# A change to a kernel

A Trainium2 kernel in raw Bass. Each change is traced through the code before it is run; then its result is given, and at the end why.

## The inputs

From the reference program:

~~~python
kernel_name = 'mk_gnn_preln_d2_gnn_r8_460af6'
~~~

The reference program's inputs, by name, type and shape:

~~~text
x: float32 [1250, 512]
src: int32 [21250]
dst: int32 [21250]
node_vec1: float32 [1250, 1]
L0_gnn_f_w1: float32 [64, 16]
L0_gnn_f_b1: float32 [16]
L0_gnn_f_w2: float32 [16, 16]
L0_gnn_f_b2: float32 [16]
L0_gnn_s1_w: float32 [4, 16, 512]
L0_gnn_s1_b: float32 [4, 512]
L0_gnn_b1_w: float32 [4, 16, 512]
L0_gnn_b1_b: float32 [4, 512]
L0_gnn_wq: float32 [4, 512, 512]
L0_gnn_bq: float32 [4, 512]
L0_gnn_wk: float32 [4, 512, 512]
L0_gnn_bk: float32 [4, 512]
L0_gnn_wv: float32 [4, 512, 512]
L0_gnn_bv: float32 [4, 512]
L0_gnn_wo: float32 [4, 512, 512]
L0_gnn_bo: float32 [4, 512]
L0_gnn_s2_w: float32 [4, 16, 512]
L0_gnn_s2_b: float32 [4, 512]
L0_gnn_b2_w: float32 [4, 16, 512]
L0_gnn_b2_b: float32 [4, 512]
L0_gnn_m_w1: float32 [4, 512, 512]
L0_gnn_m_b1: float32 [4, 512]
L0_gnn_m_w2: float32 [4, 512, 512]
L0_gnn_m_b2: float32 [4, 512]
L1_gnn_W1: float32 [512, 512]
L1_gnn_b1: float32 [512]
L1_gnn_W2: float32 [512, 512]
L1_gnn_b2: float32 [512]
~~~

## The kernel

This version passes the check below. Parts that the changes do not touch are left out, as marked.

~~~python
from contextlib import ExitStack
import concourse.bass as bass
from concourse import mybir
ALU = mybir.AluOpType
ACT = mybir.ActivationFunctionType
F32 = mybir.dt.float32
F32R = mybir.dt.float32r
F16 = mybir.dt.float16
BF16 = mybir.dt.bfloat16
I32 = mybir.dt.int32
U32 = mybir.dt.uint32
AX_X = mybir.AxisListType.X
N = 1250
# ... lines 14 to 16 left out
H = 4
# ... lines 18 to 20 left out
T = 125
NT = N // T
W = 2 * T
NC = NT // 2
KD = D // 128
EC = E // T
TRIO = 3
ECP = EC + TRIO
KC = 96
UNITS = 2 * H
# ... lines 31 to 35 left out
FLOOR = 1e30
MAGIC = 1.5 * 2.0 ** 23
COLS = [(0, 512), (512, 1024), (1024, N)]
PIECES = [(0, 4), (4, 8), (8, NT)]
AHEAD = 2
AHEAD_OF = "sb y yT yTp zC v_e ct ct_t ct_e ttr Te zB k_e Tp q_st qg wa vt".split()
# ... lines 42 to 44 left out
def build(nc, x, src, dst, node_vec1, f_w1, f_b1, f_w2, f_b2, s1_w, s1_b, b1_w, b1_b, wq, bq, wk, bk, wv, bv,
# ... lines 46 to 49 left out
    with ExitStack() as ctx:
# ... lines 51 to 58 left out
        def sb(name, shape, dt=F32):
# ... lines 60 to 67 left out
        kT = place("kT", [128, 2, KD, N], F32R, r_kv)
# ... lines 69 to 71 left out
        P = pbuf[:, :].rearrange("p (b n) -> p b n", b=2)
# ... lines 73 to 79 left out
        bt = place("bt", [T, 2, N], F32, r_bt)
# ... lines 81 to 93 left out
        SB = place("SB", [T, N], F32, r_sb)
# ... lines 95 to 102 left out
        qg = place("qg", [128, 2, KD, W], F32R, r_qg)
# ... lines 104 to 200 left out
        b_rows = [in_wm(f"b_rows{i}", [T, N]) for i in range(2)]
        early3 = packer(r_qg, r_qg + 2 * 4 * KD * W)
        xsum = early3("xsum", [T, NT])
        xsq = early3("xsq", [T, NT])
        nmean = early3("nmean", [T, NT])
        squares = early3("squares", [T, 2, D])
        fw1 = early("fw1", [2 * NFREQ, C])
        fw2 = early("fw2", [C, C])
        fb = early("fb", [C, 2])
        freq_i = early("freq_i", [2 * NFREQ, 1], I32)
        freq = early("freq", [2 * NFREQ, 1])
        offs = early("offs", [2 * NFREQ, 1])
        brow = early("brow", [3 * L * KD + KD, 128])
        low_i = early("low_i", [128, NT + 1], I32)
        low = early("low", [128, NT + 1])
        mm_ = early("mm_", [128, 2, 6])
        cand = early("cand", [128, 2, 2 * NT])
        rel = early("rel", [128, 2, 2 * NT])
        red = early("red", [2 * NT, 1])
        rtab = early("rtab", [1, 6 * NT])
        tab = early("tab", [1, 3 * NT], I32)
        tab0 = early("tab0", [1, NT], I32)
        ps = ctx.enter_context(nc.psum_tensor("ps", [128, 8, 512], F32))
# ... lines 224 to 229 stand in the diff
        ps_q = ps[:, 6:8, :]
        CONSTS = 16
        EARLY_CONSTS = 8
        s = {}
        for name in ("x_ld edge_ld small_ld brow_ld ident consts edge_f edge_t edgeT brow_t cols emb_u emb_r emb_f emb emb_h "
                     "h1 cond_mm condT rm rel cand cand_t red red_t tab prefix tabi onehot0 onehot1 oh_used0 oh_used1 ct_mm ct ct_t ct_e "
                     "i_sum i_sq i_st c_ld0 c_ld1 bln bmask bdone bst_out0 bst_out1 cnt_out0 cnt_out1 condS0 condS lnhi lnS onesr "
                     "bn stats lnv r0 nw xn sb ysc y yTp yT condc "
                     "ldA ldLN ldO ldM ldM2 woh woS oTh q_mm q_e k_mm k_e v_mm v_e "
                     "lnz zb zm S ttr exp dmx rden P Tp Te PV oT wo_mm zB st0 st1 qg qgh q_st q_ld khi vt vhi Thi wa_hi wa wm_hi wmS yThi hhi hraw ldG "
                     "h_mm h_e o_mm zC ldB "
                     "g_cnt g_c6 g_c7 g_c8 g_c9 g_x zx g_xd g_nb g_eye g_H g_dg g_diag g_bc g_disb g_hs_mm g_hh g_hs g_ag g_agd g_agr g_agh "
                     "g_agT g_w2h g_w2 g_row g_tri g_wide g_gath g_h5 g_h5e g_b5 g_ft g_fin g_fz g_out z0 settled").split():
            s[name] = sem(name)
        block = ctx.enter_context(nc.Block())
        def rows(ap2):
            return ((0, LOW_ROWS), (LOW_ROWS, T))
        def settled(eng):
            eng.sem_inc(s["settled"], 1)
        @block.sync
        def _(sp):
            def move(to, of, name):
                for a, b in ((0, LOW_ROWS), (LOW_ROWS, T)):
# ... lines 253 to 292 left out
            def load_bias(g, u):
                for a, b in ((0, LOW_ROWS), (LOW_ROWS, T)):
                    start = g * W + u * T + a
                    view = bias_dram[bass.ds(start, b - a), :] if not isinstance(g, int) else bias_dram[start:start + b - a, :]
                    sp.dma_start(bt[a:b, u, :], view).then_inc(s[f"st{u}"], 16)
# ... lines 298 to 302 left out
            load_ln(0, s1_w, s1_b, b1_w, b1_b)
            by_tile = counts_dram.rearrange("(a p) m -> p a m", p=T)
            for t in range(NT):
                sp.wait_ge(s["ct_e"], AHEAD + 3 * (t + 1))
                move(by_tile[:, :, t * T:(t + 1) * T], cblk[t % 2], f"cnt_out{t % 2}")
            for i in range(2):
                sp.wait_ge(s[f"cnt_out{i}"], NT * 16)
            def load_counts(i):
                move(c_rows[i % 2], counts_dram[i * T:(i + 1) * T, :], f"c_ld{i % 2}")
            def bias_row(i):
                sp.wait_ge(s["bdone"], i + 1)
                move(bias_dram[i * T:(i + 1) * T, :], b_rows[i % 2], f"bst_out{i % 2}")
                if i + 2 < NT:
                    load_counts(i + 2)
            sp.wait_ge(s["wa"], AHEAD + 3)
            for i in range(2):
                load_counts(i)
            def load_x(tiles):
                for i in tiles:
                    move(xs[:, i, :] if i < 8 else ztmp[:, i - 8, :], x[i * T:(i + 1) * T, :], "g_x")
            def layer(l, last, first=False):
                for i, c in enumerate(PROJECTED[:-1]):
# ... lines 325 to 334 stand in the diff
                for u in range(2):
                    load_bias(0, u)
                sp.wait_ge(s["q_st"], AHEAD + 16 * (NC - 1) * (l + 1))
                settled(sp)
                load_output_biases(l)
                if first:
                    for t in (NT - 2, NT - 1):
                        bias_row(t)
                    for i in range(2):
                        sp.wait_ge(s[f"bst_out{i}"], NT * 16)
                    load_o(l)
                    load_m(l)
                with sp.Fori(0, NC - 1) as g:
                    G = l * NC + g
                    sp.wait_ge(s["qg"], AHEAD + H * (G + 1))
                    sp.dma_start(qc_flat, q_view(g + 1)).then_inc(s["q_ld"], 16)
                    for u in range(2):
                        sp.wait_ge(s["ttr"], AHEAD + (UNITS * G + UNITS - 1 + u))
                        load_bias(g + 1, u)
                sp.wait_ge(s["lnz"], l + 1)
                settled(sp)
                load_ln(l, s2_w, s2_b, b2_w, b2_b)
                sp.wait_ge(s["ttr"], AHEAD + UNITS * NC * (l + 1))
# ... lines 358 to 395 left out
        def _(pool):
# ... lines 397 to 456 left out
            def q_head(l, g_, h):
# ... lines 458 to 463 left out
                g.tensor_copy(qg[:, 0, h, :], qc[:, h, :]).then_inc(s["qgh"], 1)
                pool.wait_ge(s["qgh"], H * G + h + 1)
                settled(pool)
                g.tensor_tensor(qg[:, 1, h, :], qc[:, h, :], qg[:, 0, h, :].bitcast(F32), ALU.subtract).then_inc(s["qg"], 1)
            def v_split(l, n, us=range(2)):
                for u in us:
                    i = 2 * (l * NC + n) + u
                    pool.wait_ge(s["vt"], AHEAD + i + 1)
# ... lines 472 to 475 left out
                    g.tensor_tensor(vl, ztmp[:, u, :], vh.bitcast(F32), ALU.subtract).then_inc(s["v_e"], 1)
# ... lines 477 to 521 left out
            def layer(l, last):
# ... lines 523 to 528 left out
                for h in range(H):
                    pool.wait_ge(s["S"], UNITS * NC * l + 2 * h + 2)
# ... lines 531 to 534 left out
                with pool.Fori(1, NC - 1) as g_:
                    G = l * NC + g_
                    for h in range(H):
                        pool.wait_ge(s["S"], UNITS * G + 2 * h + 2)
# ... lines 539 to 541 left out
                pool.wait_ge(s["exp"], UNITS * NC * (l + 1) - 2)
# ... lines 543 to 586 left out
        def _(act):
            sc = nc.scalar
            def embedding():
                act.wait_ge(s["emb_f"], 1)
                sc.activation(embT[:, :], phr[:, :], ACT.Sin, scale=6.2831850).then_inc(s["emb"], 1)
            def h1_out(i):
                a, b = COLS[i]
# ... lines 594 to 596 left out
            def cond_out(i):
                a, b = COLS[i]
                act.wait_ge(s["cond_mm"], i + 1)
                sc.activation(condT[0:C, a:b], ps[0:C, 7, 0:b - a], ACT.Identity, bias=fb[:, 1:2]).then_inc(s["condT"], 1)
            def count_out(t):
# ... lines 602 to 604 left out
                sc.activation(ct[t % 2], psf[0:T, ACC[t % 2]:ACC[t % 2] + N], ACT.Copy, accum_out=deg[:, t:t + 1]).then_inc(s["ct"], 1)
# ... lines 606 to 612 left out
            def bias_halves(i):
                act.wait_ge(s[f"c_ld{i % 2}"], 32 * (i // 2 + 1))
                if i >= 2:
                    act.wait_ge(s[f"bst_out{i % 2}"], 32 * (i // 2))
                sc.activation(b_rows[i % 2][:, :], c_rows[i % 2][:, :], ACT.Ln, bias=ln_at[:, :]).then_inc(s["bln"], 1)
                act.wait_ge(s["bln"], i + 1)
                sc.activation(c_rows[i % 2][:, :], c_rows[i % 2][:, :], ACT.Relu, bias=big[:, :], scale=-BIG).then_inc(s["bmask"], 1)
# ... lines 620 to 623 left out
            def node_rsqrt():
                act.wait_ge(s["i_sq"], NT)
                sc.activation(dis_a[:, :], xsq[:, :], ACT.Ln, bias=eps[:, :], scale=1.0 / D).then_inc(s["i_st"], 1)
                act.wait_ge(s["i_st"], 2)
                sc.activation(dis0[:, :], dis_a[:, :], ACT.Exp, scale=-0.5).then_inc(s["i_st"], 1)
# ... lines 629 to 632 left out
            def node_squares(tiles):
                act.wait_ge(s["i_st"], 1)
                for t in tiles:
                    if t >= 2:
                        act.wait_ge(s["i_sq"], t - 1)
                    sc.activation(squares[:, t % 2, :], z[:, t, :], ACT.Square, bias=nmean[:, t:t + 1],
                                  accum_out=xsq[:, t:t + 1]).then_inc(s["i_sq"], 1)
            def cond_upper():
                act.wait_ge(s["condT"], 3)
                sc.activation(condS[0:C + 1, :], condT[:, :], ACT.Copy)
                sc.activation(condS[32:32 + C + 1, :], condT[:, :], ACT.Copy).then_inc(s["condS0"], 1)
            def node_relu():
                act.wait_ge(s["i_st"], 9)
                for t in range(NT):
                    sc.activation(z[:, t, :], z[:, t, :], ACT.Relu, bias=dis_b[:, t:t + 1], scale=dis[:, t:t + 1]).then_inc(s["z0"], 1)
            def rsqrt0(f):
                act.wait_ge(s["stats"], f + 1)
                sc.activation(lnv[:, :], mv[:, :, 1], ACT.Ln, bias=eps[:, :]).then_inc(s["lnv"], 1)
                act.wait_ge(s["lnv"], f + 1)
                sc.activation(r0[:, :], lnv[:, :], ACT.Exp, scale=-0.5).then_inc(s["r0"], 1)
            count_out(0)
            embedding()
            act.wait_ge(s["consts"], CONSTS)
            for t in range(1, NT):
                if 2 <= t <= 4:
# ... lines 658 to 664 stand in the diff
                    node_relu()
                if t == 8:
                    rsqrt0(0)
                if t == 7:
                    cond_upper()
                count_out(t)
# ... lines 671 to 678 stand in the diff
                f = 2 * NC * L + c
                act.wait_ge(s["g_nb"], c + 1)
                act.wait_ge(s["yTp"], AHEAD + 2 * f - 2)
                for u in range(2):
                    e = sc.activation((xn if c % 2 else y)[:, u, :], z[:, 2 * c + u, :], ACT.Relu, bias=nt_a[:, u:u + 1], scale=rstd[:, u:u + 1])
                e.then_inc(s["y"], 1)
            def yT_out(f, yT=yT):
                for a in range(2):
                    act.wait_ge(s["yTp"], AHEAD + 2 * f + a + 1)
                    sc.activation(yT[:, 0, 2 * a:2 * a + 2].rearrange("p k n -> p (k n)"), ps_yT[:, a, 0:2 * W],
                                  ACT.Copy).then_inc(s["yThi"], 1)
            def q_out(l, n):
                act.wait_ge(s["q_st"], AHEAD + 16 * (l * (NC - 1) + n))
                act.wait_ge(s["qg"], AHEAD + H * NC * l)
                for j in range(KD):
                    if j % 2 == 0:
                        act.wait_ge(s["q_mm"], KD * (l * NC + n) + j + 2)
                        settled(act)
                    sc.activation(qc[:, j, :], ps_q[:, j // 2, (j % 2) * W:(j % 2 + 1) * W], ACT.Identity,
                                  bias=cols[:, bass.ds(l * KD + j, 1)], scale=SCALE).then_inc(s["q_e"], 1)
            def k_out(l, n):
                c = PROJECTED[n]
                for j in range(KD):
# ... lines 702 to 704 left out
                    sc.activation(kT[:, 0, j, c * W:(c + 1) * W], ps_yT[:, j // 2, (j % 2) * W:(j % 2 + 1) * W], ACT.Identity,
# ... lines 706 to 716 left out
                act.wait_ge(s["wmS"], 2 * l + 2)
                sc.activation(wa[:, i, 0], wa_raw[:, i], ACT.Copy).then_inc(s["wa_hi"], 1)
            def split_m(l):
                act.wait_ge(s["ldM"], 16 * (l + 1))
                act.wait_ge(s["PV"], H * NC * (l + 1))
                sc.activation(wmS[:, 0, 0], wm[:, 2], ACT.Copy).then_inc(s["wm_hi"], 1)
                act.wait_ge(s["ldM2"], 16 * (l + 1))
                sc.activation(wmS[:, 1, 0], m2r[:, :, :], ACT.Copy).then_inc(s["wm_hi"], 1)
            def exp_unit(U, u, own=True):
                act.wait_ge(s["ttr"], AHEAD + U + 1)
                sc.activation(P[:, u, :], SB[:, :] if own else P[:, u, :], ACT.Exp, bias=nmx[:, u:u + 1], scale=-1.0,
                              accum_out=den[:, u:u + 1]).then_inc(s["exp"], 1)
            def turn_out(U, h, u):
                for i, (a, b) in enumerate(PIECES):
                    act.wait_ge(s["Tp"], AHEAD + 3 * U + i + 1)
                    sc.activation(PT[:, h % 2, 0, a:b, u * T:(u + 1) * T],
                                  ps_T[0:T, i, 0:(b - a) * T].rearrange("p (t n) -> p t n", n=T), ACT.Copy).then_inc(s["Thi"], 1)
            def attn_out(G, h):
                act.wait_ge(s["PV"], H * G + h + 1)
                sc.activation(outTg[:, h, :], ps_q[:, h % 2, 0:W], ACT.Copy).then_inc(s["oTh"], 1)
            def unit(G, k, last):
                turn_out(UNITS * G + k, k // 2, k % 2)
# ... lines 739 to 746 stand in the diff
            def attn_first(G):
                unit(G, 0, False)
                attn_out(G - 1, H - 1)
                unit(G, 1, False)
            def attn_rest(G):
                for k in range(2, UNITS):
                    unit(G, k, False)
                    if k % 2:
                        attn_out(G, k // 2 - 1)
            def attn_end(G, norm):
                U = UNITS * G
                for k in range(2, 5):
                    unit(G, k, True)
                    if k % 2:
                        attn_out(G, k // 2 - 1)
                turn_out(U + 5, 2, 1)
                attn_out(G, 1)
                turn_out(U + 6, 3, 0)
                exp_unit(U + 7, 1, False)
                rsqrt0(norm)
                attn_out(G, 2)
                turn_out(U + 7, 3, 1)
                attn_out(G, 3)
            def whole_out(t):
                act.wait_ge(s["g_eye"], t + 1)
                sc.activation(whole[t][:, :], counts[t][:, :], ACT.Copy, accum_out=hsum[:, t:t + 1]).then_inc(s["g_H"], 1)
            def rows_out(i, bank, tile):
                act.wait_ge(s["g_hs_mm"], i + 1)
                sc.activation(hsH[:, tile, :], ps_q[0:T, bank, :], ACT.Copy, scale=dis[:, tile:tile + 1]).then_inc(s["g_hh"], 1)
            def degrees():
                act.wait_ge(s["g_dg"], 1)
                sc.activation(dis_a[:, :], dis_b[:, :], ACT.Ln).then_inc(s["g_dg"], 1)
                act.wait_ge(s["g_dg"], 2)
                sc.activation(dis0[:, :], dis_a[:, :], ACT.Exp, scale=-0.5).then_inc(s["g_dg"], 1)
            def layer(l, last, first=False):
                f = 2 * NC * l
                act.wait_ge(s["zm"], 2 * NC * l)
                for n in range(NC - 1):
                    yT_out(f + n, yT if n % 2 else yTb)
# ... lines 786 to 797 stand in the diff
                    for i in (NT - 2, NT - 1):
                        bias_halves(i)
                attn_begin(UNITS * NC * l)
                with act.Fori(0, NC - 1) as g_:
                    attn_rest(l * NC + g_)
                    attn_first(l * NC + g_ + 1)
                f2 = 2 * NC * l + NC
                attn_end(l * NC + NC - 1, f2)
                yT_out(f2)
                split_m(l)
                if last:
                    for c in range(NC):
                        if c:
                            yT_out(f2 + c)
                        if c < NC - 1:
                            rsqrt0(f2 + c + 1)
                        else:
                            front_relu(0)
                        h_out(l, c)
                        if c == 0:
                            split_next(l, 0, 0, 32)
                        if c == NC - 2:
# ... lines 820 to 856 left out
            for j in range(KD):
                for p, (a, b) in enumerate(COLS):
# ... lines 859 to 867 left out
        def _(dve):
# ... lines 869 to 926 left out
            def one_hots(t):
                ring = t % 2
                first = dve.value_load(tab[0:1, t:t + 1], min_val=0, max_val=ECP - TRIO)
                trios = dve.value_load(tab[0:1, NT + t:NT + t + 1], min_val=1, max_val=EC // TRIO + 1)
                before = 0 if t < 2 else dve.value_load(tab[0:1, 2 * NT + t:2 * NT + t + 1], min_val=0, max_val=(EC // TRIO + 1) * NT)
                with dve.Fori(0, trios) as i:
                    used = dve.snap((before + i) * TRIO)
                    chunk0 = dve.snap((first + i * TRIO).with_bounds(min_val=0, max_val=ECP - TRIO))
# ... lines 935 to 968 left out
            def first_ln_low():
                dve.wait_ge(s["lnhi"], 1)
                q = slice(32, 32 + C + 1)
                v.tensor_tensor(lnS[q, :, :], lnw[q, :, :], lnS[q, :, :].bitcast(F32), ALU.subtract).then_inc(s["lnS"], 1)
# ... lines 973 to 975 left out
            def edge_bias(i):
                dve.wait_ge(s["bln"], i + 1)
                dve.wait_ge(s["bmask"], i + 1)
                v.tensor_tensor(b_rows[i % 2][:, :], b_rows[i % 2][:, :], c_rows[i % 2][:, :], ALU.subtract).then_inc(s["bdone"], 1)
# ... lines 980 to 1027 left out
                    e = v.tensor_tensor(y[:, u, :], y[:, u, :], ps_sb[:, u, 1, :], ALU.add)
                e.then_inc(s["y"], 1)
            def yT_low(f, yT=yT):
                for a in range(2):
                    dve.wait_ge(s["yThi"], 2 * f + a + 1)
                    v.tensor_tensor(yT[:, 1, 2 * a:2 * a + 2].rearrange("p k n -> p (k n)"), ps_yT[:, a, 0:2 * W],
                                    yT[:, 0, 2 * a:2 * a + 2].bitcast(F32).rearrange("p k n -> p (k n)"),
                                    ALU.subtract).then_inc(s["yT"], 1)
            def split_m(l, i):
                dve.wait_ge(s["wm_hi"], 2 * l + i + 1)
                v.tensor_tensor(wmS[:, i, 1], m2r[:, :, :] if i else wm[:, 2], wmS[:, i, 0].bitcast(F32), ALU.subtract).then_inc(s["wmS"], 1)
            def k_out(l, n):
                c = PROJECTED[n]
                for j in range(KD):
                    if j % 2 == 0:
                        dve.wait_ge(s["khi"], KD * (l * NC + n) + j + 2)
                        settled(dve)
                    v.scalar_tensor_tensor(out=kT[:, 1, j, c * W:(c + 1) * W], in0=ps_yT[:, j // 2, (j % 2) * W:(j % 2 + 1) * W],
                                           scalar=cols[:, bass.ds(l * KD + (L * KD + j), 1)],
                                           in1=kT[:, 0, j, c * W:(c + 1) * W].bitcast(F32), op0=ALU.add,
                                           op1=ALU.subtract).then_inc(s["k_e"], 1)
            def v_out(l, n, u):
                dve.wait_ge(s["ldA"], 64 * (l + 1))
# ... lines 1051 to 1057 stand in the diff
                    dve.wait_ge(s["exp"], U)
# ... lines 1059 to 1065 stand in the diff
                v.tensor_scalar(dmx[:, u:u + 1], den[:, u:u + 1], 1e-30, None, ALU.max).then_inc(s["dmx"], 1)
                dve.wait_ge(s["dmx"], U + 1)
                v.reciprocal(rden[:, u:u + 1], dmx[:, u:u + 1]).then_inc(s["rden"], 1)
                dve.wait_ge(s["rden"], U + 1)
                v.tensor_scalar(P[:, u, :], P[:, u, :], rden[:, u:u + 1], None, ALU.mult).then_inc(s["P"], 1)
            def turn_low(U, h, u):
                for i, (a, b) in enumerate(PIECES):
                    dve.wait_ge(s["Thi"], 3 * U + i + 1)
                    o = PT[:, h % 2, :, a:b, u * T:(u + 1) * T]
                    v.tensor_tensor(o[:, 1], ps_T[0:T, i, 0:(b - a) * T].rearrange("p (t n) -> p t n", n=T),
                                    o[:, 0].bitcast(F32), ALU.subtract).then_inc(s["Te"], 1)
            def out_low(G, h):
                dve.wait_ge(s["oTh"], H * G + h + 1)
                v.tensor_tensor(outTl[:, h, :], ps_q[:, h % 2, 0:W], outTg[:, h, :].bitcast(F32), ALU.subtract).then_inc(s["oT"], 1)
            def attn_add(l, g_):
                G = l * NC + g_
                for u in range(2):
                    dve.wait_ge(s["zb"], 2 * G + u + 1)
                    dve.wait_ge(s["wo_mm"], 2 * G + u + 1)
                    v.tensor_tensor(tile_of(g_, u), ps_q[0:T, u, :], tile_of(g_, u), ALU.add).then_inc(s["zB"], 1)
            def mlp_add(l, c, yT=yT, weights=(), last=False):
                a = l * NC + c
                for u in range(2):
# ... lines 1089 to 1099 left out
            def unit(G, k, last):
                n = k + 2
                score_max(G + n // UNITS, UNITS * G + n, n % 2, False, not (last and k == 4))
                turn_low(UNITS * G + k, k // 2, k % 2)
                normalise(UNITS * G + n, n % 2)
# ... lines 1105 to 1110 left out
            def attn_rest(l, g_):
                for k in range(2, UNITS):
# ... lines 1113 to 1115 left out
            def attn_end(l, f2):
                G = l * NC + NC - 1
                U = UNITS * G
# ... lines 1119 to 1123 left out
                score_max(G, U + 7, 1, False, False)
# ... lines 1125 to 1128 left out
                normalise(U + 7, 1)
# ... lines 1130 to 1145 left out
                front_rstd(f)
                v.scalar_tensor_tensor(out=nt_a[:, :], in0=mv[:, :, 0], scalar=-1.0, in1=rstd[:, :], op0=ALU.mult,
                                       op1=ALU.mult).then_inc(s["g_nb"], 1)
            def add_x(c):
                dve.wait_ge(s["g_x"], 32 * NT)
                dve.wait_ge(s["zC"], AHEAD + 2 * NC * (L - 1) + 2 * (c + 1))
                for i in (2 * c, 2 * c + 1):
                    v.tensor_tensor(z[:, i, :], z[:, i, :], xs[:, i, :], ALU.add).then_inc(s["g_xd"], 1)
            def front_relu(c):
                front_sums(c)
                front_scale(c)
            def rows_low(i, bank, tile):
                dve.wait_ge(s["g_hh"], i + 1)
                v.scalar_tensor_tensor(out=hsL[:, tile, :], in0=ps_q[0:T, bank, :], scalar=dis[:, tile:tile + 1],
                                       in1=hsH[:, tile, :].bitcast(F32), op0=ALU.mult, op1=ALU.subtract).then_inc(s["g_hs"], 1)
            def degrees():
                v.tensor_scalar(dis_b[:, :], deg[:, :], 1.0, None, ALU.add).then_inc(s["g_dg"], 1)
                dve.wait_ge(s["g_dg"], 3)
                v.tensor_tensor(dis_a[:, :], dis_b[:, :], dis0[:, :], ALU.mult).then_inc(s["g_dg"], 1)
                dve.wait_ge(s["g_dg"], 4)
                v.tensor_tensor(dis_a[:, :], dis_a[:, :], dis0[:, :], ALU.mult).then_inc(s["g_dg"], 1)
                dve.wait_ge(s["g_dg"], 5)
                v.tensor_scalar(dis_b[:, :], dis_a[:, :], -0.5, 1.5, ALU.mult, ALU.add).then_inc(s["g_dg"], 1)
# ... lines 1169 to 1179 stand in the diff
                v_out(l, n, 1)
            def layer(l, last, first=False):
                f = 2 * NC * l
# ... lines 1183 to 1207 stand in the diff
                normalise(U + 2, 0)
                normalise(U + 3, 1)
                with dve.Fori(0, NC - 1) as g_:
                    attn_rest(l, g_)
                    attn_first(l, g_ + 1)
                f2 = 2 * NC * l + NC
                attn_end(l, f2)
                yT_low(f2)
                split_m(l, 0)
                attn_add(l, NC - 1)
                split_m(l, 1)
                dve.wait_ge(s["zB"], AHEAD + f + 2 * NC)
                settled(dve)
                for c in range(NC - 1):
                    weights = () if c == 0 or (last and c > 1) else (c - 1, 0 if last else 3 - c)
                    front_stats(f2 + c + 1, c + 1)
                    if weights:
                        split_next(l, *weights, (0,))
                    front_norm(f2 + c + 1, c + 1)
                    if weights:
                        split_next(l, *weights, (1, 2))
                    front_mod(f2 + c + 1)
                    if last and c == 3:
                        front_sums(0)
                    mlp_add(l, c, yT, weights, last)
                    if last and c == 3:
                        add_x(1)
                dve.wait_ge(s["zC"], AHEAD + f + 2 * (NC - 1))
                if last:
                    front_relu(1)
                else:
                    front_stats(f2 + NC, PROJECTED[0])
                    front_norm(f2 + NC, PROJECTED[0])
                    front_mod(f2 + NC)
                mlp_add(l, NC - 1, yT if last else yTb)
            for t in range(NT):
                if t == 8:
                    dve.wait_ge(s["z0"], NT)
                    front_stats(0, PROJECTED[0])
                if t == 9:
                    front_norm(0, PROJECTED[0])
                one_hots(t)
# ... lines 1250 to 1262 stand in the diff
            yT_low(0, yTb)
            layer(0, False, True)
            for l in range(1, L - 1):
                layer(l, False)
            layer(L - 1, True)
            fg = 2 * NC * L
            dve.wait_ge(s["zC"], AHEAD + fg)
            dve.wait_ge(s["zx"], 6)
            for c in range(1, NC):
                if c + 1 < NC:
                    front_relu(c + 1)
                yT_low(fg + c, yTb if c % 2 else yT)
                for u in range(2):
                    rows_low(2 * (c - 1) + u, u, 2 * (c - 1) + u)
                if c == 1:
                    dve.wait_ge(s["g_row"], 1)
                    for a in range(2):
                        e = v.tensor_copy(rowid[:, :, a], row_i[:, :])
                    e.then_inc(s["g_row"], 1)
            dve.wait_ge(s["g_bc"], 1)
            dve.wait_ge(s["wa"], AHEAD + 3 * L + 1)
            v.tensor_copy(disb[:, :], psf[:, 0:N]).then_inc(s["g_disb"], 1)
# ... lines 1285 to 1312 left out
            def agg_low(i):
                j, (a, b) = i // 3, COLS[i % 3]
# ... lines 1315 to 1317 left out
            for i in range(3 * KD):
                j, (a, b) = i // 3, COLS[i % 3]
                dve.wait_ge(s["g_ag"], i + 1)
                v.tensor_tensor(agg32[:, j, a:b], psf[:, 1536 * (j % 2) + a:1536 * (j % 2) + b], disb[:, a:b], ALU.mult).then_inc(s["g_agd"], 1)
# ... lines 1322 to 1335 left out
        def _(pe):
# ... lines 1337 to 1357 left out
            def open_counts(t):
                if t >= 2:
                    pe.wait_ge(s["ct"], AHEAD + t - 1)
                for a, b in COLS:
                    mm(psf[0:T, ACC[t % 2] + a:ACC[t % 2] + b], zeros16[:, 0:T], zeros16[:, 0:b - a], start=True, stop=False,
                       skip_group_check=True)
            def count_tile(t, trios, before):
                ring, o = t % 2, ACC[t % 2]
                with pe.Fori(0, trios) as i:
                    done = pe.snap((before + i) * TRIO)
                    for q in range(TRIO):
                        slot = ring * TRIO + q
                        pe.wait_ge(s[f"onehot{ring}"], done + (q + 1))
                        for a, b in COLS:
                            e = mm(psf[0:T, o + a:o + b], oh_dst[:, slot, 0:T], oh_src[:, slot, a:b], start=False, stop=False,
# ... lines 1373 to 1375 left out
                for a, b in COLS:
                    e = mm(psf[0:T, o + a:o + a + 2], zeros16[:, 0:T], zeros16[:, 0:2], start=False, stop=True, skip_group_check=True)
# ... lines 1378 to 1395 left out
            def condition(i):
                first, n = i < 3, i % 3
                a, b = COLS[n]
# ... lines 1399 to 1401 left out
                if not first:
                    pe.wait_ge(s["h1"], n + 1)
                mm(ps[0:C, 7, 0:b - a], (fw1 if first else fw2)[:, :], (embT if first else h1T)[:, a:b], start=True,
                   stop=True).then_inc(s["emb_h" if first else "cond_mm"], 1)
            for t in range(1, NT):
# ... lines 1407 to 1416 left out
                elif 5 <= t <= 7:
                    pe.wait_ge(s["condT"], t - 4)
                turn_counts(t - 1, 1)
            def product(out_, lhs, rhs, start, stop):
                for i, (a, b) in enumerate(((0, 0), (0, 1), (1, 0))):
                    e = mm(out_, lhs(a), rhs(b), start=start and i == 0, stop=stop and i == 2)
                return e
# ... lines 1424 to 1444 left out
            def features(out_banks, w, rhs, name, f=None, free=None):
                for j in range(KD):
                    if free is not None and j % 2 == 0:
                        pe.wait_ge(s[free[0]], AHEAD + free[1] - 1 + j // 2)
                    for k in range(KD):
                        if f is not None and j == 0 and k % 2 == 0:
                            pe.wait_ge(s["yT"], AHEAD + 2 * f + k // 2 + 1)
                        e = product(out_banks[:, j // 2, (j % 2) * W:(j % 2 + 1) * W], lambda i: w[:, i, k, j * 128:(j + 1) * 128],
                                    lambda i: rhs[:, i, k, :], k == 0, k == KD - 1)
                    e.then_inc(s[name], 1)
            def nodes(u, lhs, w, blocks=None):
                for k in range(KD):
                    if blocks is not None:
                        pe.wait_ge(s["h_e"], blocks + k + 1)
                    e = product(ps_q[0:T, u, :], lambda i: lhs[:, i, k, u * T:(u + 1) * T], lambda i: w[:, i, k, :],
                                k == 0, k == KD - 1)
                return e
            def project(l, n):
                a, f = l * NC + n, 2 * NC * l + n
                x_ = yT if n % 2 else yTb
                pe.wait_ge(s["wa"], AHEAD + 3 * l + 1)
                features(ps_q, WQ, x_, "q_mm", f, ("vt", 2 * a) if n else ("zC", 2 * NC * l))
                if n < NC - 1:
                    scale_bias(f + 1, 2 * l)
                pe.wait_ge(s["wa"], AHEAD + 3 * l + 2)
                features(ps_yT, WK, x_, "k_mm")
                pe.wait_ge(s["q_e"], KD * (a + 1))
                pe.wait_ge(s["wa"], AHEAD + 3 * (l + 1))
                nodes(0, x_, WV).then_inc(s["v_mm"], 1)
                if n < NC - 1:
                    turn_y(f + 1, KD * (a + 1))
# ... lines 1476 to 1484 stand in the diff
                features(ps_q, wmS[:, 0], yT, "h_mm", f, ("zC", 2 * a) if c else ("zB", 2 * NC * (l + 1)))
                if next_norm is not None:
                    scale_bias(f + 1, next_norm)
                pe.wait_ge(s["hraw"], KD * a + 2)
                pe.wait_ge(s["wmS"], 2 * l + 2)
                nodes(0, hT, wmS[:, 1], KD * a).then_inc(s["o_mm"], 1)
                turn_y(f + 1)
                pe.wait_ge(s["hraw"], KD * (a + 1))
                nodes(1, hT, wmS[:, 1]).then_inc(s["o_mm"], 1)
            def scores(G, U, h, u):
                pe.wait_ge(s["qg"], AHEAD + (H * G + h + 1))
                pe.wait_ge(s["ttr"], AHEAD + U)
# ... lines 1497 to 1503 stand in the diff
                    for m in range(a, b):
                        e = turn(ps_T[0:T, p, (m - a) * T:(m - a + 1) * T], P[:, u, m * T:(m + 1) * T], ident[0:T, 0:T])
                    e.then_inc(s["Tp"], 1)
            def attend(G, h, part):
                ms = (range(0, NT // 2), range(NT // 2, NT), range(NT))[part]
                if part != 1:
                    pe.wait_ge(s["Te"], AHEAD + 3 * UNITS * G + 3 * (2 * h + 2))
                    if h < 2:
                        pe.wait_ge(s["zB"], AHEAD + 2 * G)
                    else:
                        pe.wait_ge(s["oT"], H * G + h - 1)
                for m in ms:
                    e = product(ps_q[:, h % 2, 0:W], lambda i: V[:, i, m, h * DH:(h + 1) * DH], lambda i: PT[:, h % 2, i, m, :],
                                m == 0, m == NT - 1)
                if part != 0:
                    e.then_inc(s["PV"], 1)
            def unit(G, k, last):
                n = k + 2
                if n < UNITS or not last:
                    scores(G + n // UNITS, UNITS * G + n, n % UNITS // 2, n % 2)
                turn_probs(UNITS * G + k, k % 2)
            def attn_first(G):
# ... lines 1526 to 1529 left out
            def attn_rest(G, begun=False):
                for k in range(2, UNITS):
# ... lines 1532 to 1535 left out
                        unit(G, k, False)
                        attend(G, k // 2 - 1, k % 2)
            def attn_end(G, f, i):
                for k in range(2, 6):
                    unit(G, k, True)
                    attend(G, k // 2 - 1, k % 2)
                unit(G, 6, True)
                attend(G, 2, 0)
                attend(G, 2, 1)
                unit(G, 7, True)
                pe.wait_ge(s["ttr"], AHEAD + UNITS * (G + 1))
                scale_bias(f, i, 3 * (UNITS * G + 7) + 1)
                attend(G, 3, 2)
                turn_y(f)
                attn_project(G)
            def attn_project(G):
                pe.wait_ge(s["oT"], H * (G + 1))
                for u in range(2):
                    for k in range(KD):
                        e = product(ps_q[0:T, u, :], lambda i: (outTg, outTl)[i][:, k, u * T:(u + 1) * T], lambda i: WOS[:, 1 - i, k, :],
                                    k == 0, k == KD - 1)
                    e.then_inc(s["wo_mm"], 1)
            def layer(l, last):
# ... lines 1559 to 1565 stand in the diff
                attn_rest(l * NC, True)
                pe.wait_ge(s["woS"], l + 1)
                settled(pe)
                attn_first(l * NC + 1)
                with pe.Fori(1, NC - 1) as g_:
                    attn_rest(l * NC + g_)
                    attn_first(l * NC + g_ + 1)
                attn_end(l * NC + NC - 1, 2 * NC * l + NC, 2 * l + 1)
                for c in range(NC - 1):
                    mlp(l, c, 2 * l + 1)
                mlp(l, NC - 1, None if last else 2 * l + 2)
            pe.wait_ge(s["ct"], AHEAD + NT)
            scale_bias(0, 0)
            turn_counts(NT - 2, 2)
            for p in range(3):
                turn_counts(NT - 1, p)
            turn_y(0)
            pe.wait_ge(s["ct_e"], AHEAD + 3 * NT)
            for l in range(L - 1):
                layer(l, False)
            layer(L - 1, True)
            fg = 2 * NC * L
            for c in range(NC):
# ... lines 1589 to 1598 left out
                if c == 2:
                    pe.wait_ge(s["g_diag"], 1)
                    pe.wait_ge(s["onesr"], 1)
                    for a, b in COLS:
                        e = mm(psf[:, a:b], ones[:, :], diags[:, a:b], start=True, stop=True)
                    e.then_inc(s["g_bc"], 1)
            def gather_rows(j, p):
                a, b = COLS[p]
# ... lines 1607 to 1609 left out
                for m in range(NT):
# ... lines 1611 to 1613 left out
                    for i, half in enumerate((hsH, hsL)):
                        mm(psf[:, o + a:o + b], half[:, m, j * 128:(j + 1) * 128], whole[m][:, a:b], start=m == 0 and i == 0,
                           stop=False, skip_group_check=True)
            def add_rest(j, p):
                a, b = COLS[p]
                o = 1536 * (j % 2)
                mm(psf[:, o + a:o + b], hs5[0][:, j * 128:(j + 1) * 128], rest5[:, a:b], start=False, stop=True,
# ... lines 1621 to 1661 left out
            for t in range(NT):
# ... lines 1663 to 1668 left out
                for k in range(KD):
                    e = product(ps_q[0:T, t % 2, :], lambda i: (aggH, aggL)[i][:, k, t * T:(t + 1) * T],
# ... lines 1671 to 1712 left out
~~~

## The check

Each version is built for the chip and then run in the instruction-level simulator with its race detector on. The run must end, and the outputs must be finite and agree with the reference within bounds. A version can fail by a data race, a semaphore race, a deadlock, NaN or inf, wrong values, a read of memory that it has not written, or a refusal by the build. The simulator fills memory that was never written with NaN and refuses most reads of bytes that still belong to an earlier tile.

## Change 1, to the kernel above

~~~diff
--- before.py
+++ after.py
@@ -224,6 +224,7 @@
         psf = ps[:, :, :].rearrange("p b n -> p (b n)")
         ACC = (0, 1536)
         ps_S = psf[0:T, 0:N]
+        ps_S2 = psf[0:T, 1536:1536 + N]
         ps_sb = ps[0:T, 0:4, :].rearrange("p (u a) n -> p u a n", u=2)
         ps_T = ps[:, 3:6, :]
         ps_yT = ps[:, 4:6, :]
@@ -325,10 +326,11 @@
                     sp.wait_ge(s["q_e"], KD * (l * NC + i + 1))
                     sp.dma_start(q_view(c), qc_flat).then_inc(s["q_st"], 16)
                     if first:
-                        for t in (2 * i, 2 * i + 1):
+                        for t in (range(2 * i - 1, 2 * i + 1) if i else (0,)):
                             bias_row(t)
                 sp.wait_ge(s["q_mm"], KD * NC * (l + 1))
                 if first:
+                    bias_row(2 * NC - 3)
                     for i in range(2):
                         sp.wait_ge(s[f"bst_out{i}"], 32)
                 settled(sp)
@@ -658,7 +660,7 @@
                     h1_out(t - 2)
                 elif 5 <= t <= 7:
                     cond_out(t - 5)
-                if t == 5:
+                if t == 6:
                     sc.preload_act_table_set("natural_log_exp_and_others")
                     node_rsqrt()
                 if t == 7:
@@ -671,8 +673,8 @@
                 blocks_out(t - 1)
                 if t <= 2:
                     node_sums(range(5 * t - 5, 5 * t))
-                elif t <= 4:
-                    node_squares(range(5 * t - 15, 5 * t - 10))
+                elif t in (4, 5):
+                    node_squares(range(5 * t - 20, 5 * t - 15))
                 if t == 2:
                     split_wa_hi()
             def front_relu(c):
@@ -739,8 +741,8 @@
                 exp_unit(UNITS * G + k + 2, k % 2, not (last and k == 4))
             def attn_begin(U):
                 exp_unit(U, 0, False)
+                exp_unit(U + 1, 1, False)
                 turn_out(U, 0, 0)
-                exp_unit(U + 1, 1, False)
                 turn_out(U + 1, 0, 1)
                 exp_unit(U + 2, 0)
                 exp_unit(U + 3, 1, False)
@@ -786,12 +788,15 @@
                     if last and n == 2:
                         degrees()
                     rsqrt0(f + n + 1)
+                    if first and n:
+                        bias_halves(2 * n - 1)
                     q_out(l, n)
                     k_out(l, n)
                     if first:
-                        for i in (2 * n, 2 * n + 1):
-                            bias_halves(i)
+                        bias_halves(2 * n)
                 yT_out(f + NC - 1, yTb)
+                if first:
+                    bias_halves(2 * NC - 3)
                 q_out(l, NC - 1)
                 k_out(l, NC - 1)
                 if first:
@@ -1051,7 +1056,7 @@
                 dve.wait_ge(s["v_mm"], 2 * (l * NC + n) + u + 1)
                 dve.wait_ge(s["v_e"], AHEAD + 2 * (l * NC + n) - 1 + u)
                 v.tensor_tensor(ztmp[:, u, :], ps_q[0:T, u, :], bvb[:, :], ALU.add).then_inc(s["vt"], 1)
-            def score_max(G, U, u, first=False, own=True):
+            def score_max(G, U, u, first=False, own=True, banks=ps_S):
                 dve.wait_ge(s["S"], U + 1)
                 dve.wait_ge(s[f"st{u}"], 32 * (G + 1))
                 if own:
@@ -1059,7 +1064,7 @@
                 elif not first:
                     dve.wait_ge(s["Tp"], AHEAD + (3 * (U - 1)))
                 settled(dve)
-                v.tensor_tensor_reduce(out=SB[:, :] if own else P[:, u, :], in0=ps_S, in1=bt[:, u, :], scale=-1.0, scalar=FLOOR,
+                v.tensor_tensor_reduce(out=SB[:, :] if own else P[:, u, :], in0=banks, in1=bt[:, u, :], scale=-1.0, scalar=FLOOR,
                                        op0=ALU.add, op1=ALU.min, accum_out=nmx[:, u:u + 1]).then_inc(s["ttr"], 1)
             def normalise(U, u):
                 dve.wait_ge(s["exp"], U + 1)
@@ -1169,11 +1174,13 @@
                 dve.wait_ge(s["g_dg"], 6)
                 v.tensor_tensor(dis[:, :], dis_b[:, :], dis0[:, :], ALU.mult).then_inc(s["g_dg"], 1)
                 dve.wait_ge(s["g_dg"], 7)
-            def project(l, n):
+            def project(l, n, first):
                 f, c = 2 * NC * l + n + 1, PROJECTED[n + 1]
                 front_stats(f, c)
                 front_norm(f, c)
                 front_mod(f)
+                if first and n:
+                    edge_bias(2 * n - 1)
                 k_out(l, n)
                 v_out(l, n, 0)
                 yT_low(f, yTb if n % 2 else yT)
@@ -1183,25 +1190,27 @@
                 dve.wait_ge(s["zC"], AHEAD + f)
                 settled(dve)
                 for n in range(NC - 1):
-                    project(l, n)
+                    project(l, n, first)
                     if last and n == 1:
                         degrees()
                     if first:
-                        for i in (2 * n, 2 * n + 1):
-                            edge_bias(i)
+                        edge_bias(2 * n)
+                if first:
+                    edge_bias(2 * NC - 3)
                 k_out(l, NC - 1)
+                if first:
+                    edge_bias(NT - 2)
                 U = UNITS * NC * l
                 v_out(l, NC - 1, 0)
                 score_max(l * NC, U, 0, True, False)
+                score_max(l * NC, U + 1, 1, True, False, ps_S2)
+                normalise(U, 0)
+                normalise(U + 1, 1)
                 v_out(l, NC - 1, 1)
-                if first:
-                    edge_bias(NT - 2)
-                normalise(U, 0)
-                score_max(l * NC, U + 1, 1, True, False)
                 if first:
                     edge_bias(NT - 1)
                 turn_low(U, 0, 0)
-                normalise(U + 1, 1)
+                dve.wait_ge(s["vt"], AHEAD + 2 * NC * (l + 1))
                 score_max(l * NC, U + 2, 0)
                 turn_low(U + 1, 0, 1)
                 score_max(l * NC, U + 3, 1, False, False)
@@ -1250,13 +1259,14 @@
                 if t == 0:
                     columns()
                     embed()
-                if t == 2:
+                if t == 3:
                     node_mean()
                 if t in (4, 5, 6):
                     split_wa_lo(6 - t)
                 if t == 5:
+                    first_ln_low()
+                if t == 6:
                     node_rstd()
-                    first_ln_low()
                 if t == 7:
                     cond_low()
             front_mod(0)
@@ -1476,9 +1486,8 @@
                 else:
                     pe.wait_ge(s["k_e"], AHEAD + KD * NC * (l + 1))
                     scores(l * NC, UNITS * NC * l, 0, 0)
+                    second_scores(l * NC)
                 nodes(1, x_, WV).then_inc(s["v_mm"], 1)
-                if n == NC - 1:
-                    scores(l * NC, UNITS * NC * l + 1, 0, 1)
             def mlp(l, c, next_norm):
                 a, f = l * NC + c, 2 * NC * l + NC + c
                 pe.wait_ge(s["wmS"], 2 * l + 1)
@@ -1497,7 +1506,13 @@
                 for a, b in COLS:
                     e = product(psf[0:T, a:b], lambda i: qg[:, i, h, u * T:(u + 1) * T], lambda i: kT[:, i, h, a:b], True, True)
                 e.then_inc(s["S"], 1)
-            def turn_probs(U, u):
+            def second_scores(G):
+                for a, b in COLS:
+                    e = product(psf[0:T, 1536 + a:1536 + b], lambda i: qg[:, i, 0, T:2 * T], lambda i: kT[:, i, 0, a:b], True, True)
+                e.then_inc(s["S"], 1)
+            def turn_probs(U, u, first=False):
+                if first:
+                    pe.wait_ge(s["ttr"], AHEAD + U + 2)
                 pe.wait_ge(s["P"], U + 1)
                 pe.wait_ge(s["Te"], AHEAD + 3 * U)
                 for p, (a, b) in enumerate(PIECES):
@@ -1559,7 +1574,7 @@
                 for n in range(NC):
                     project(l, n)
                 for k in range(2):
-                    turn_probs(UNITS * NC * l + k, k)
+                    turn_probs(UNITS * NC * l + k, k, k == 0)
                     scores(l * NC, UNITS * NC * l + k + 2, 1, k)
                 pe.wait_ge(s["v_e"], AHEAD + 2 * NC * (l + 1))
                 settled(pe)
~~~

### Trace

1. The hunks in order:
- `ps_S2 = psf[0:T, 1536:1536 + N]`: banks 3 to 5, the same as `ps_T`; banks 4 and 5 are also `ps_yT`.
- SP: `bias_row` order and position.
- ACT table preload and `node_rsqrt` move to t=6; squares move to t=4 and 5.
- `attn_begin`: exp U+1 goes before `turn_out(U)`.
- ACT: odd `bias_halves` go before `q_out`.
- `score_max` gains `banks`.
- DVE: odd `edge_bias` go before `k_out`; attention start is reordered with a `vt` wait.
- DVE: `node_mean` at t=3, `first_ln_low` at 5, `node_rstd` at 6.
- PE: `second_scores` before `nodes(1)`; `turn_probs` gains a `ttr` wait.

2. SP rows. NT=10, NC=5. The loop runs i=0..3: rows (0), (1,2), (3,4), (5,6), then `bias_row(2 * NC - 3)` = 7, then 8 and 9 under `first`. Each row appears once and in order, so `bdone >= i+1` keeps its meaning. `load_counts(i + 2)` still follows `bdone` for the buffer's previous row.

3. ACT rows. n=0: 0. n=1: 1, 2. n=2: 3, 4. n=3: 5, 6. After the loop: 7, then 8, 9. DVE issues 0; 1,2; 3,4; 5,6; 7; 8; 9. Both agree with SP.

4. Does any row wait close a cycle? At n=1, `bias_halves(1)` needs `c_ld1` 32, loaded before the layer. `bias_halves(2)` needs `c_ld0` 64, issued by `bias_row(0)` after `bdone` 1, and `bst_out0` 32. At n=2, `bias_halves(3)` needs `c_ld1` 64 from `bias_row(1)`; SP reaches it after q_e of n=1, already issued by ACT. At n=3, `bias_halves(5)` needs `bias_row(3)`, reached at i=2 after q_e of n=2. `bias_halves(7)` needs `bias_row(5)` at i=3, after q_e of n=3. No row waits on an ACT instruction behind it.

5. SP then waits q_mm 20 before row 7. PE's last Q product needs `yT_low` from n=3 and earlier `vt`, neither behind `bias_row(7)`. `bdone` 8 needs ACT row 7, placed before `q_out(4)`. ACT's row 9 needs `c_ld1` 160 from `load_counts(9)` in `bias_row(7)` and `bst_out1` 128 from row 7. All are available before `load_bias`, so SP, ACT and DVE advance.

6. Can the `bst_out >= 32` wait be met by mixed increments? Row 3's store follows `bias_halves(3)`, which itself waits for `bst_out1` 32, so row 1's two DMAs land first. Closed.

7. Early phase. `node_squares(range(5 * t - 20, 5 * t - 15))` gives 0..4 and 5..9. It waits `i_st` 1, from `node_mean` after one_hots(3). ACT reaches t=4 after count 3; DVE needs nothing of ACT beyond t=2 for the mean. `node_rsqrt` at t=6 waits `i_sq` 10, issued at t=5. `node_rstd` after one_hots(6) needs `i_st` 3. `node_relu` on ACT at t=7 waits `i_st` 9, from DVE before one_hots(7). one_hots(6) needs PE on tile 6, whose `open_counts(6)` needs only `count_out(4)`. No cycle. The producer of `lnhi` is among the left-out lines; that DVE wait stays at t=5.

8. `second_scores` writes banks 3 to 5. Who used them last? `pe.wait_ge(s["k_e"], AHEAD + KD * NC * (l + 1))` precedes it. DVE's `k_out` reads `ps_yT` and incremented `k_e` after `khi`, so ACT's reads are complete too. Bank 3 was read by `front_mod`, earlier on DVE than the last `k_out`. The last project trip has no `scale_bias` or `turn_y`. Each `COLS` piece lies in one bank: 1536..2048, 2048..2560, 2560..2786. The Trainium skill's PSUM page limits a matmul to one bank and demands guarding by bank; both hold here.

9. Does it lack a wait for qg? It reads head 0, columns T to 2T. The preceding `scores` waits for head 0, and `q_head` writes `qg[:, 1, h, :]` over all W columns. Overwrite: Pool waits `S >= 8*NC*l + 2`, reached only when `second_scores` completes.

10. Reader: `score_max(..., U + 1, 1, True, False, ps_S2)` waits `S` U+2. Only DVE reads, one PSUM input with SBUF `bt`, which the VectorE rule allows. Next writer of banks 3 to 5 is `turn_probs(U)`, which waits `ttr >= AHEAD + U + 2`, exactly the completion of that reduction. Banks 0 to 2: `scores(U+2)` also waits `ttr` AHEAD+U+2. Meanwhile `nodes(1)` uses bank 7 only.

11. DVE start, l=0, U=0: v_out(0), max 0, max 1, normalise 0 (exp 1), normalise 1 (exp 2), v_out(1), edge 9, turn_low 0. ACT: exp 0, exp 1, turn_out 0. Exp 1 needs `ttr` AHEAD+2, before DVE's first exp wait. ACT reaches exp after row 9, which needs no later DVE work. PE gets P 1, transposes, ACT copies, and `turn_low` follows. v_out(1) needs v_mm and Pool's `v_e`, neither needing turn_low. No deadlock.

12. `S` U+2 formerly implied that `nodes(1)` had finished reading `x_` and WV; it no longer does. What now runs beside that read? Among others, writes to `P[:, 1, :]`, nmx, den, dmx and rden. `P[:, 0, :]` already ran beside it. `P` is carved from `pbuf`; its placement is left out, and no printed line overlays `x_` or WV on it. `SB` is first written by `score_max(U + 2, 0)`, now behind `dve.wait_ge(s["vt"], AHEAD + 2 * NC * (l + 1))`. That value equals the count after v_out(1), which itself waited for `nodes(1)`.

13. Reuse of `P[:, 0]` by exp U+2: ACT has passed both `turn_out` calls, hence Tp of U. `P[:, 1]` for U+3 waits Tp `3*(U+2)`. Attend needs `v_e` for all chunks, so bank 7 is free of v_out(1). For l=1 the same offsets shift by 8·NC·l; PE, DVE and ACT all count with it.

14. Weighing: every moved row and every new score access is matched by a count that fits. The riskiest access is the second score tile in banks 3 to 5, closed by the `k_e` wait before it and the `ttr` wait in `turn_probs`. What remains is an unseen overlay on `pbuf`. The forecast is a pass.

Verdict before the run: it passes the check (chance of passing: 84 in 100).

### Result

The version passed the check. It also gave the right result on a Trainium2 chip.

## Why change 1 passed

A near version failed with a data race:

~~~text
RaceCondition: Single-core race (core 0)
WRITE(SB_65) without proper synchronization with prior op READ(bvb_64) which is DVE instruction #559, but this WRITE is only synchronized with DVE instructions through #557.
Prior Instruction I-6024 : DVE TensorTensor wait:S[v_e]>=10 out=[dt.float32@ztmp_88_set+512:[[1024, 125], [1, 512]]] in=[dt.float32@ps_set+3584:[[4096, 125], [1, 512]], dt.float32@bvb_64_set:[[512, 125], [1, 512]]] op=AluOpType.add  update:S[vt]++1
[cut]
~~~

From that version to this one:

~~~diff
--- before.py
+++ after.py
@@ -1211,4 +1211,5 @@
                     edge_bias(NT - 1)
                 turn_low(U, 0, 0)
+                dve.wait_ge(s["vt"], AHEAD + 2 * NC * (l + 1))
                 score_max(l * NC, U + 2, 0)
                 turn_low(U + 1, 0, 1)
~~~

The easiest place to break was the first write of `SB` by `score_max(l * NC, U + 2, 0)`. The near version's message says that this memory held `bvb`, still read by `v_out(l, NC - 1, 1)`: the prior instruction adds `bvb`, waits `v_e` and increments `vt`. The `SB` write was synchronized only through DVE #557, and the read is #559.

Before the change `v_out(l, NC - 1, 1)` stood ahead of both `normalise` calls. Their waits on `dmx` and `rden`, raised by later DVE instructions, likely made its completion known before `SB` was written. The change puts both calls ahead of it, so their waits no longer cover it. `turn_low(U, 0, 0)` waits `Thi` for unit U, a chain that starts from P written earlier.

`dve.wait_ge(s["vt"], AHEAD + 2 * NC * (l + 1))` restores the order. `v_out` raises `vt` once per call, 2·NC calls a layer, so the value is met only when the last call completes. That wait is the only line that differs. The deciding rule comes from the message: DVE program order alone does not order the write after the read. The Trainium skill's VectorE page likewise says that the DRAIN is no data-visibility fence, though it measured reads after writes. The near version on a chip: not run.

The second score tile is held by `k_e` before it and by `ttr` at `AHEAD + U + 2` after it.

The trace in hindsight. The forecast was right. Step 12 reached the deciding line and its count, 2·NC·(l+1) plus `AHEAD`, correctly. It treated the wait as cover for the PE's reads in `nodes(1)` and named no overlay of `SB` with `bvb`, so the hazard was closed almost by accident. Step 14 ranked the second score tile as riskiest; the near run points to `SB` instead. Step 12 rested on left-out placements of `P`, step 7 on the left-out producer of `lnhi`; the pass in the simulator settles both doubts for the check.

To carry over. When a DVE instruction is moved past the self-waits of its neighbours, list every operand it reads, biases included, and look for a completion wait before the next DVE write to memory that may overlay one of them.
